# A change to a kernel

A Trainium2 kernel in raw Bass. Each change is traced through the code before it is run; then its result is given, and at the end why.

## The inputs

The reference program's inputs, by name, type and shape:

~~~text
dense_ctx: float32 [2048, 16]
ids: int32 [2048, 32]
tbl_0: float32 [1000, 128]
tbl_1: float32 [12500, 128]
tbl_2: float32 [1000, 128]
tbl_3: float32 [1000, 128]
tbl_4: float32 [1250, 128]
tbl_5: float32 [12500, 128]
tbl_6: float32 [125000, 128]
tbl_7: float32 [1000, 128]
tbl_8: float32 [1250, 128]
tbl_9: float32 [12500, 128]
tbl_10: float32 [1000, 128]
tbl_11: float32 [1000, 128]
tbl_12: float32 [1250, 128]
tbl_13: float32 [1000, 128]
tbl_14: float32 [12500, 128]
tbl_15: float32 [12500, 128]
tbl_16: float32 [1000, 128]
tbl_17: float32 [1000, 128]
tbl_18: float32 [12500, 128]
tbl_19: float32 [1000, 128]
tbl_20: float32 [1000, 128]
tbl_21: float32 [1000, 128]
tbl_22: float32 [1000, 128]
tbl_23: float32 [1000, 128]
tbl_24: float32 [1000, 128]
tbl_25: float32 [12500, 128]
tbl_26: float32 [12500, 128]
tbl_27: float32 [12500, 128]
tbl_28: float32 [1000, 128]
tbl_29: float32 [1000, 128]
tbl_30: float32 [1000, 128]
tbl_31: float32 [1000, 128]
W_top1: float32 [512, 512]
b_top1: float32 [512]
W_top2: float32 [512, 256]
b_top2: float32 [256]
W_top3: float32 [256, 1]
~~~

## The kernel

This version passes the check below.

~~~python
from contextlib import ExitStack
import concourse.bass as bass
from concourse import mybir
F32 = mybir.dt.float32
F32R = mybir.dt.float32r
I32 = mybir.dt.int32
ALU = mybir.AluOpType
ACT = mybir.ActivationFunctionType
P = 128
N_FEAT = 32
N_DENSE = 16
HALF = N_FEAT // 2
N_SEL = 12
SEL_ROWS = 1000
SEL_K = 8
SEL_P = SEL_ROWS // SEL_K
SEL_P16 = SEL_P // 16 * 16
K_HALF = SEL_K // 2
N_GATH = N_FEAT - N_SEL
CHUNK = 4
CHUNKS = [(c, min(CHUNK, N_GATH - c)) for c in range(0, N_GATH, CHUNK)]
NC = len(CHUNKS)
PAIR = 2 * P
UNITS = N_SEL // 2
UNIT_SLOTS = 3
RAW_SLOTS = 4
def feature_slots(shapes):
    small = [f for f in range(N_FEAT) if shapes[f][0] == SEL_ROWS]
    selected = small[:N_SEL]
    return selected, [f for f in range(N_FEAT) if f not in selected]
def weight_rows(slots):
    def pair(a, b):
        i, j = sorted((slots[a], slots[b]))
        return i * N_FEAT - i * (i + 1) // 2 + j - i - 1
    n_pairs = N_FEAT * (N_FEAT - 1) // 2
    rows = []
    for g in [8 * k + e + 2 * j for k in range(2) for e in range(2) for j in range(4)]:
        for f in range(N_FEAT):
            h = f - HALF
            if f < HALF:
                rows.append(pair(f, g + HALF))
            elif h < g:
                rows.append(pair(f, g + HALF))
            elif h > g:
                rows.append(pair(g, h))
            else:
                rows.append(n_pairs + g)
    return rows
def dlrm_tower(nc, dense, ids, ids_selected, tables_selected, tables_gathered,
               w1, b1, w2, b2, w3, identity, row_numbers, upper_mask, out):
    n_samples = ids.shape[0]
    n_tiles = n_samples // P
    n_pairs = n_tiles // 2
    last = n_pairs - 1
    h1_n, h2_n = w2.shape
    K1, K2, K3 = w1.shape[0] // P, h1_n // P, h2_n // P
    assert n_pairs >= 3 and (K1, K2, K3) == (4, 4, 2) and NC == 5 and UNITS == 6 and n_pairs >= 4
    with ExitStack() as ctx:
        def sb(name, shape, dt=F32):
            return ctx.enter_context(nc.sbuf_tensor(name, shape, dt))
        def psum(name, shape, dt=F32):
            return ctx.enter_context(nc.psum_tensor(name, shape, dt))
        def sem(name):
            return ctx.enter_context(nc.semaphore(name))
        rows_T = sb("rows_T", [P, 2, P, N_FEAT])
        table_hi = sb("table_hi", [P, N_SEL, SEL_K, P], F32R)
        table_lo = sb("table_lo", [P, N_SEL, SEL_K, P], F32R)
        gathered = sb("gathered", [P, 2, N_GATH, P])
        onehot = sb("onehot", [P, 2, K_HALF, 2, PAIR], F32R)
        id_rows = sb("id_rows", [P, UNIT_SLOTS, 2, PAIR], I32)
        tile_ids = sb("tile_ids", [P, n_tiles, N_GATH], I32)
        dense_sb = sb("dense_sb", [P, n_tiles, 2, N_DENSE])
        ident = sb("ident", [P, P])
        row_no = sb("row_no", [P, SEL_K])
        dense_now = sb("dense_now", [P, 2, N_DENSE])
        upper = sb("upper", [P, HALF // 2, HALF], I32)
        diagonal = sb("diagonal", [P, HALF // 2, HALF])
        pairs = sb("pairs", [P, 2, 2, HALF, N_FEAT])
        w1_sb = sb("w1_sb", [P, K1, h1_n])
        w2_sb = sb("w2_sb", [P, K2, h2_n])
        w3_sb = sb("w3_sb", [P, K3])
        b1_sb = sb("b1_sb", [P, K2])
        b2_sb = sb("b2_sb", [P, K3])
        x0 = sb("x0", [P, K1, PAIR])
        x1 = sb("x1", [P, K2, PAIR])
        x2 = sb("x2", [P, K3, PAIR])
        y_sb = sb("y_sb", [1, PAIR])
        raw_slots = [pairs[:, 0, :, :, :].rearrange("p h g f -> p (h g f)"),
                     pairs[:, 1, :, :, :].rearrange("p h g f -> p (h g f)"),
                     x0[:, :, :].rearrange("p k s -> p (k s)"),
                     x1[:, :, :].rearrange("p k s -> p (k s)")]
        def raw(f):
            return raw_slots[f % RAW_SLOTS]
        sel_ps = psum("sel_ps", [P, 2, 2, PAIR])
        gram_ps = psum("gram_ps", [P, 4 * 16 * N_FEAT])
        work_ps = psum("work_ps", [P, 2, CHUNK, P])
        chunk_bank = [0, 1, 0, 0, 1, 1, 1, 1, 1, 1]
        pairs_bank = [1, 0]
        def layer_ps(bank, n):
            return work_ps[:, bank, 2 * n:2 * n + 2, :].rearrange("p a s -> p (a s)")
        def blocks():
            return gram_ps[:, :].rearrange("p (s q g e) -> p q g e s", q=4, g=HALF, e=2)
        row_no_in = sem("row_no_in")
        ident_in = sem("ident_in")
        consts_in = sem("consts_in")
        weights_in = sem("weights_in")
        table_in = [sem(f"table_in{f}") for f in range(N_SEL)]
        id_row_in = [sem(f"id_row_in{s}") for s in range(UNIT_SLOTS)]
        first_ids_in = sem("first_ids_in")
        tile_ids_in = sem("tile_ids_in")
        chunk_in = [[sem(f"chunk_in{b}_{c}") for c in range(NC)] for b in range(2)]
        hi_ready = sem("hi_ready")
        table_ready = sem("table_ready")
        onehot_ready = sem("onehot_ready")
        onehot_used = sem("onehot_used")
        sel_moved = sem("sel_moved")
        chunk_turned = sem("chunk_turned")
        chunk_moved = sem("chunk_moved")
        gram_done = sem("gram_done")
        gram_read = sem("gram_read")
        pairs_merged = sem("pairs_merged")
        pairs_ready = sem("pairs_ready")
        x0_done = sem("x0_done")
        x0_ready = sem("x0_ready")
        x1_done = sem("x1_done")
        x1_ready = sem("x1_ready")
        x2_done = sem("x2_done")
        x2_ready = sem("x2_ready")
        y_done = sem("y_done")
        y_ready = sem("y_ready")
        out_stored = sem("out_stored")
        def at(i, o, per_pair, more=0):
            return i * per_pair + (o * per_pair + more)
        def known_first(i, o):
            return isinstance(i, int) and i + o == 0
        block = ctx.enter_context(nc.Block())
        @block.sync
        def _(sp):
            def load_id_rows(i, o, u):
                slot = u % UNIT_SLOTS
                if u >= UNIT_SLOTS:
                    sp.wait_ge(onehot_ready, at(i, o, 2 * UNITS, 2 * (u - UNIT_SLOTS + 1)))
                elif not known_first(i, o):
                    sp.wait_ge(onehot_ready, at(i, o - 1, 2 * UNITS, 2 * (u + UNITS - UNIT_SLOTS + 1)))
                rows = ids_selected[2 * u:2 * u + 2, bass.ds(at(i, o, PAIR), PAIR)]
                sp.dma_start(id_rows[:, slot, :, :], rows.unsqueeze(0).broadcast_to([P, 2, PAIR])
                             ).then_inc(id_row_in[slot], 16)
            def load_table(f):
                if f >= RAW_SLOTS:
                    sp.wait_ge(table_ready, f - RAW_SLOTS + 1)
                sp.dma_start(raw(f)[0:SEL_P16, :], tables_selected[f, 0:SEL_P16, :]).then_inc(table_in[f], 16)
                sp.dma_start(raw(f)[SEL_P16:SEL_P, :], tables_selected[f, SEL_P16:SEL_P, :]
                             ).then_inc(table_in[f], 16)
            sp.dma_start(row_no[:, :], row_numbers).then_inc(row_no_in, 16)
            load_id_rows(0, 0, 0)
            load_table(0)
            load_table(1)
            load_id_rows(0, 0, 1)
            load_table(2)
            sp.dma_start(ident[:, :], identity).then_inc(ident_in, 16)
            load_table(3)
            for u in range(2, UNITS):
                load_id_rows(0, 0, u)
                load_table(2 * u)
                load_table(2 * u + 1)
            for q in range(4):
                for e in range(2):
                    part = slice(32 * q + 16 * e, 32 * q + 16 * e + 16)
                    sp.dma_start(upper[part, :, :], upper_mask[0:16, e::2, :]).then_inc(consts_in, 16)
                    sp.dma_start(diagonal[part, :, :], identity[e:HALF:2, 0:HALF].unsqueeze(0).broadcast_to(
                        [16, HALF // 2, HALF])).then_inc(consts_in, 16)
                    sp.dma_start(dense_sb[part, :, :, :].rearrange("s t h k -> s (t h) k"),
                                 dense.rearrange("(t s q) k -> q s t k", s=16, q=4)[q]).then_inc(consts_in, 16)
            for src, dst in ((w1.rearrange("(k p) n -> p k n", p=P), w1_sb[:, :, :]),
                             (w2.rearrange("(k p) n -> p k n", p=P), w2_sb[:, :, :]),
                             (w3, w3_sb[:, :]), (b1, b1_sb[:, :]), (b2, b2_sb[:, :])):
                sp.dma_start(dst, src).then_inc(weights_in, 16)
            with sp.Fori(0, n_pairs - 1) as i:
                for u in range(UNITS):
                    load_id_rows(i, 1, u)
            sp.wait_ge(out_stored, n_pairs * 16)
        @block.gpsimd
        def _(pool):
            for p in range(n_pairs):
                for t in range(2):
                    if p == 0 and t == 0:
                        pool.wait_ge(first_ids_in, 16)
                    elif p == 0:
                        pool.wait_ge(tile_ids_in, 16)
                    for c, (first, n) in enumerate(CHUNKS):
                        if p > 0:
                            pool.wait_ge(chunk_turned, 2 * NC * (p - 1) + NC * t + c + 1)
                        pool.nop(nofuse=True)
                        for g in range(first, first + n):
                            slot_id = tile_ids[:, 2 * p + t, g:g + 1]
                            nc.gpsimd.indirect_dma_start(
                                gathered[:, t, g, :], None, tables_gathered[g],
                                bass.IndirectOffsetOnAxis(ap=slot_id, axis=0)).then_inc(chunk_in[t][c], 16)
        @block.tensor
        def _(pe):
            def turn(i, o, cc):
                t, c = divmod(cc, NC)
                first, n = CHUNKS[c]
                pe.wait_ge(chunk_in[t][c], at(i, o, 16 * n, 16 * n))
                if cc == 1 and not known_first(i, o):
                    pe.wait_ge(sel_moved, at(i, o, UNITS, 1))
                elif cc == 4 and known_first(i, o):
                    pe.wait_ge(chunk_moved, 2)
                elif cc == 4:
                    pe.wait_ge(x0_ready, at(i, o - 1, 2, 1))
                elif cc >= 2:
                    pe.wait_ge(chunk_moved, at(i, o, 2 * NC, 1 if cc == 2 else cc))
                for g in range(n):
                    last_op = nc.tensor.transpose(work_ps[:, chunk_bank[cc], g, :], gathered[:, t, first + g, :],
                                                  ident[:, :])
                last_op.then_inc(chunk_turned, 1)
            def select(i, o, u):
                for h in range(2):
                    pe.wait_ge(onehot_ready, at(i, o, 2 * UNITS, 2 * u + h + 1))
                    if h == 0 and u >= 2:
                        pe.wait_ge(sel_moved, at(i, o, UNITS, u - 1))
                    elif h == 0 and not known_first(i, o):
                        pe.wait_ge(sel_moved, at(i, o - 1, UNITS, UNITS + u - 1))
                    for e in range(2):
                        for kk in range(K_HALF):
                            k = h * K_HALF + kk
                            for part in (table_hi, table_lo):
                                last_op = nc.tensor.matmul(sel_ps[:, u % 2, e, :], part[0:SEL_P, 2 * u + e, k, :],
                                                           onehot[0:SEL_P, h, kk, e, :],
                                                           start=(e == 0 and k == 0 and part is table_hi),
                                                           stop=(e == 1 and k == SEL_K - 1 and part is table_lo))
                    last_op.then_inc(onehot_used, 1)
            def gram(i, o, t, h):
                if h == 0:
                    pe.wait_ge(chunk_moved, at(i, o, 2 * NC, NC * (t + 1)))
                if t == 0 and h == 0:
                    pe.wait_ge(sel_moved, at(i, o, UNITS, UNITS))
                if not (known_first(i, o) and t == 0 and h == 0):
                    pe.wait_ge(gram_read, at(i, o, 4, 2 * t + h))
                for s in range(P // 8):
                    first = P // 2 * h + 4 * s
                    rows = rows_T[:, t, first:first + 4, :].rearrange("p a g -> p (a g)")
                    last_op = nc.tensor.matmul(gram_ps[:, P * s:P * s + P], rows, rows, start=True, stop=True)
                last_op.then_inc(gram_done, 1)
            def turn_pairs(i, o, t, bank):
                pe.wait_ge(pairs_ready, at(i, o, 2, t + 1))
                for k in range(2):
                    for h in range(2):
                        g = HALF // 2 + 4 * k
                        last_op = nc.tensor.transpose(
                            work_ps[:, bank, 2 * k + h, :],
                            pairs[:, t, h, g:g + 4, :].rearrange("p g f -> p (g f)"), ident[:, :])
                last_op.then_inc(x0_done, 1)
            def layer3(i, o):
                pe.wait_ge(x2_ready, at(i, o, 1, 1))
                for k in range(K3):
                    last_op = nc.tensor.matmul(layer_ps(1, 0)[0:1, :], w3_sb[:, k:k + 1], x2[:, k, :],
                                               start=(k == 0), stop=(k == K3 - 1))
                last_op.then_inc(y_done, 1)
            def layer1(i, o, m):
                for n in range(2):
                    for k in range(K1):
                        first = (2 * m + n) * P
                        last_op = nc.tensor.matmul(layer_ps(0, n), w1_sb[:, k, first:first + P],
                                                   x0[:, k, :], start=(k == 0), stop=(k == K1 - 1))
                last_op.then_inc(x1_done, 1)
            def layer2(i, o):
                pe.wait_ge(x1_ready, at(i, o, 2, 2))
                for n in range(K3):
                    for k in range(K2):
                        last_op = nc.tensor.matmul(layer_ps(0, n), w2_sb[:, k, n * P:(n + 1) * P],
                                                   x1[:, k, :], start=(k == 0), stop=(k == K2 - 1))
                last_op.then_inc(x2_done, 1)
            def to_first_gram(i, o):
                turn(i, o, 0)
                turn(i, o, 1)
                select(i, o, 2)
                turn(i, o, 2)
                pe.wait_ge(chunk_moved, at(i, o, 2 * NC, 2))
                turn_pairs(i, o - 1, 0, pairs_bank[0])
                select(i, o, 3)
                turn(i, o, 3)
                select(i, o, 4)
                turn(i, o, 4)
                pe.wait_ge(chunk_moved, at(i, o, 2 * NC, 4))
                turn_pairs(i, o - 1, 1, pairs_bank[1])
                select(i, o, 5)
                turn(i, o, 5)
                pe.wait_ge(x0_ready, at(i, o - 1, 2, 2))
                layer1(i, o - 1, 0)
                turn(i, o, 6)
                gram(i, o, 0, 0)
                turn(i, o, 7)
                pe.wait_ge(x1_ready, at(i, o - 1, 2, 1))
                layer1(i, o - 1, 1)
                gram(i, o, 0, 1)
                turn(i, o, 8)
            for u in range(UNITS):
                pe.wait_ge(table_ready, 2 * u + 2)
                select(0, 0, u)
                if u == 1:
                    pe.wait_ge(ident_in, 16)
                for cc in ((), (0,), (1, 2), (3, 4), (5,), (6, 7))[u]:
                    turn(0, 0, cc)
            turn(0, 0, 8)
            gram(0, 0, 0, 0)
            select(0, 1, 0)
            gram(0, 0, 0, 1)
            turn(0, 0, 9)
            gram(0, 0, 1, 0)
            select(0, 1, 1)
            gram(0, 0, 1, 1)
            pe.wait_ge(weights_in, 80)
            with pe.Fori(0, n_pairs - 2) as i:
                to_first_gram(i, 1)
                select(i, 2, 0)
                turn(i, 1, 9)
                layer2(i, 0)
                gram(i, 1, 1, 0)
                select(i, 2, 1)
                layer3(i, 0)
                gram(i, 1, 1, 1)
            def layer1_tile(t):
                for n in range(K2):
                    for k in range(K1):
                        last_op = nc.tensor.matmul(work_ps[:, t, n, :], w1_sb[:, k, n * P:(n + 1) * P],
                                                   x0[:, k, t * P:(t + 1) * P],
                                                   start=(k == 0), stop=(k == K1 - 1))
                last_op.then_inc(x1_done, 1)
            def layer2_tile(t):
                pe.wait_ge(x1_ready, 2 * last + t + 1)
                for n in range(K3):
                    for k in range(K2):
                        last_op = nc.tensor.matmul(work_ps[:, t, n, :], w2_sb[:, k, n * P:(n + 1) * P],
                                                   x1[:, k, t * P:(t + 1) * P],
                                                   start=(k == 0), stop=(k == K2 - 1))
                last_op.then_inc(x2_done, 1)
            def layer3_tile(t):
                pe.wait_ge(x2_ready, last + t + 1)
                for k in range(K3):
                    last_op = nc.tensor.matmul(work_ps[0:1, t, K3, :], w3_sb[:, k:k + 1],
                                               x2[:, k, t * P:(t + 1) * P],
                                               start=(k == 0), stop=(k == K3 - 1))
                last_op.then_inc(y_done, 1)
            to_first_gram(0, last)
            turn(0, last, 9)
            layer2(0, last - 1)
            gram(0, last, 1, 0)
            layer3(0, last - 1)
            turn_pairs(0, last, 0, 0)
            gram(0, last, 1, 1)
            pe.wait_ge(x0_ready, 2 * last + 1)
            layer1_tile(0)
            pe.wait_ge(y_ready, last)
            turn_pairs(0, last, 1, 1)
            pe.wait_ge(x0_ready, 2 * last + 2)
            layer1_tile(1)
            layer2_tile(0)
            layer2_tile(1)
            layer3_tile(0)
            layer3_tile(1)
        @block.scalar
        def _(act):
            def move_chunk(i, o, cc):
                t, c = divmod(cc, NC)
                first, n = CHUNKS[c]
                act.wait_ge(chunk_turned, at(i, o, 2 * NC, cc + 1))
                nc.scalar.activation(
                    rows_T[:, t, :, N_SEL + first:N_SEL + first + n],
                    work_ps[:, chunk_bank[cc], 0:n, :].rearrange("p f s -> p s f"), ACT.Copy).then_inc(chunk_moved, 1)
            def move_unit(i, o, u):
                if u == 0 and not known_first(i, o):
                    act.wait_ge(gram_done, at(i, o, 4))
                act.wait_ge(onehot_used, at(i, o, 2 * UNITS, 2 * u + 2))
                nc.scalar.activation(rows_T[:, :, :, 2 * u:2 * u + 2].rearrange("p t s e -> p (t s) e"),
                                     sel_ps[:, u % 2, :, :].rearrange("p e s -> p s e"), ACT.Copy
                                     ).then_inc(sel_moved, 1)
            def move_x0(i, o, t, bank):
                act.wait_ge(x0_done, at(i, o, 2, t + 1))
                for e in range(2):
                    last_op = nc.scalar.activation(
                        x0[:, e::2, t * P:(t + 1) * P].rearrange("p k (r s) -> p k r s", s=16),
                        work_ps[:, bank, :, :].rearrange("p (k h) (q e s) -> p k h q e s", k=2, q=4, e=2)[
                            :, :, :, :, e, :].rearrange("p k h q s -> p k (h q) s"), ACT.Copy)
                last_op.then_inc(x0_ready, 1)
            def move_x1(i, o, m):
                act.wait_ge(x1_done, at(i, o, 2, m + 1))
                for n in range(2 * m, 2 * m + 2):
                    last_op = nc.scalar.activation(x1[:, n, :], layer_ps(0, n % 2), ACT.Relu,
                                                   bias=b1_sb[:, n:n + 1])
                last_op.then_inc(x1_ready, 1)
            def move_x2(i, o):
                act.wait_ge(x2_done, at(i, o, 1, 1))
                for n in range(K3):
                    last_op = nc.scalar.activation(x2[:, n, :], layer_ps(0, n), ACT.Relu,
                                                   bias=b2_sb[:, n:n + 1])
                last_op.then_inc(x2_ready, 1)
            def move_y(i, o):
                act.wait_ge(y_done, at(i, o, 1, 1))
                if not known_first(i, o):
                    act.wait_ge(out_stored, at(i, o, 16))
                nc.scalar.activation(y_sb[:, :].rearrange("p (r s q) -> p r q s", q=4, s=16),
                                     layer_ps(1, 0)[0:1, :].rearrange("p (r q s) -> p r q s", q=4, s=16),
                                     ACT.Copy).then_inc(y_ready, 1)
                act.wait_ge(y_ready, at(i, o, 1, 1))
                act.dma_start(out[:, bass.ds(at(i, o, PAIR), PAIR)], y_sb[:, :]).then_inc(out_stored, 16)
            def step(i, o):
                move_chunk(i, o, 0)
                move_chunk(i, o, 1)
                move_unit(i, o, 2)
                move_chunk(i, o, 2)
                move_x0(i, o - 1, 0, pairs_bank[0])
                move_unit(i, o, 3)
                move_chunk(i, o, 3)
                move_unit(i, o, 4)
                move_chunk(i, o, 4)
                move_x0(i, o - 1, 1, pairs_bank[1])
                move_unit(i, o, 5)
                move_chunk(i, o, 5)
                move_x1(i, o - 1, 0)
                move_chunk(i, o, 6)
                move_chunk(i, o, 7)
                move_x1(i, o - 1, 1)
                move_chunk(i, o, 8)
                move_chunk(i, o, 9)
                move_x2(i, o - 1)
            def step_and_next(i, o):
                step(i, o)
                move_y(i, o - 1)
                move_unit(i, o + 1, 0)
                move_unit(i, o + 1, 1)
            act.dma_start(tile_ids[:, 0, :], ids[0:P, :]).then_inc(first_ids_in, 16)
            act.dma_start(tile_ids[:, 1:, :], ids[P:, :].rearrange("(t p) g -> p t g", p=P)
                          ).then_inc(tile_ids_in, 16)
            def split_table(f):
                act.wait_ge(table_in[f], 32)
                nc.scalar.activation(table_hi[0:SEL_P, f, :, :].rearrange("p k d -> p (k d)"),
                                     raw(f)[0:SEL_P, :], ACT.Copy).then_inc(hi_ready, 1)
            split_table(0)
            split_table(1)
            for u in range(UNITS):
                if u + 1 < UNITS:
                    split_table(2 * u + 2)
                    split_table(2 * u + 3)
                move_unit(0, 0, u)
                for cc in ((), (0,), (1, 2), (3, 4), (5,), (6, 7))[u]:
                    move_chunk(0, 0, cc)
            move_chunk(0, 0, 8)
            move_chunk(0, 0, 9)
            move_unit(0, 1, 0)
            move_unit(0, 1, 1)
            act.wait_ge(weights_in, 80)
            step_and_next(0, 1)
            with act.Fori(0, n_pairs - 3) as i:
                step_and_next(i, 2)
            step(0, last)
            def move_x1_tile(t):
                act.wait_ge(x1_done, 2 * last + t + 1)
                for n in range(K2):
                    last_op = nc.scalar.activation(x1[:, n, t * P:(t + 1) * P], work_ps[:, t, n, :],
                                                   ACT.Relu, bias=b1_sb[:, n:n + 1])
                last_op.then_inc(x1_ready, 1)
            def move_x2_tile(t):
                act.wait_ge(x2_done, last + t + 1)
                for n in range(K3):
                    last_op = nc.scalar.activation(x2[:, n, t * P:(t + 1) * P], work_ps[:, t, n, :],
                                                   ACT.Relu, bias=b2_sb[:, n:n + 1])
                last_op.then_inc(x2_ready, 1)
            def move_y_tile(t):
                act.wait_ge(y_done, last + t + 1)
                if t == 0:
                    act.wait_ge(out_stored, 16 * last)
                nc.scalar.activation(
                    y_sb[:, t * P:(t + 1) * P].rearrange("p (r s q) -> p r q s", q=4, s=16),
                    work_ps[0:1, t, K3, :].rearrange("p (r q s) -> p r q s", q=4, s=16), ACT.Copy
                ).then_inc(y_ready, 1)
            move_y(0, last - 1)
            move_x0(0, last, 0, 0)
            move_x0(0, last, 1, 1)
            move_x1_tile(0)
            move_x1_tile(1)
            move_x2_tile(0)
            move_x2_tile(1)
            move_y_tile(0)
            move_y_tile(1)
            act.wait_ge(y_ready, last + 2)
            act.dma_start(out[:, last * PAIR:n_samples], y_sb[:, :]).then_inc(out_stored, 16)
        @block.vector
        def _(dve):
            def compare(i, o, u):
                slot = u % UNIT_SLOTS
                dve.wait_ge(id_row_in[slot], at(i, o, 16 * UNITS // UNIT_SLOTS, 16 * (u // UNIT_SLOTS + 1)))
                for h in range(2):
                    if not (known_first(i, o) and u == 0):
                        dve.wait_ge(onehot_used, at(i, o, 2 * UNITS, 2 * u + h - 1))
                    for kk in range(K_HALF):
                        k = h * K_HALF + kk
                        last_op = nc.vector.tensor_scalar(onehot[:, h, kk, :, :].rearrange("p e s -> p (e s)"),
                                                          id_rows[:, slot, :, :].rearrange("p e s -> p (e s)"),
                                                          row_no[:, k:k + 1], None, ALU.is_equal)
                    last_op.then_inc(onehot_ready, 1)
            def turn_gram(i, o, t, h):
                dve.wait_ge(gram_done, at(i, o, 4, 2 * t + h + 1))
                for q in range(4):
                    quadrant = slice(32 * q, 32 * q + 32)
                    last_op = nc.vector.transpose(pairs[quadrant, t, h, :, :], blocks()[quadrant, q, :, :, :])
                last_op.then_inc(gram_read, 1)
            def merge_pairs(i, o, t):
                dve.wait_ge(gram_read, at(i, o, 4, 2 * t + 2))
                dve.nop(nofuse=True)
                nc.vector.tensor_copy(dense_now[:, :, :].rearrange("p h k -> p (h k)"),
                                      dense_sb[:, bass.ds(at(i, o, 2, t), 1), :, :].rearrange("p t h k -> p (t h k)"))
                lower_half = pairs[:, t, :, HALF // 2:, HALF:]
                nc.vector.copy_predicated(lower_half, upper[:, :, :].unsqueeze(1).broadcast_to([P, 2, HALF // 2, HALF]),
                                          pairs[:, t, :, 0:HALF // 2, 0:HALF]).then_inc(pairs_merged, 1)
                dve.wait_ge(pairs_merged, at(i, o, 2, t + 1))
                dve.nop(nofuse=True)
                nc.vector.copy_predicated(
                    lower_half,
                    diagonal[:, :, :].bitcast(I32).unsqueeze(1).broadcast_to([P, 2, HALF // 2, HALF]),
                    dense_now[:, :, :].unsqueeze(2).broadcast_to([P, 2, HALF // 2, HALF])).then_inc(pairs_ready, 1)
            def split_table(f):
                dve.wait_ge(hi_ready, f + 1)
                nc.vector.tensor_tensor(table_lo[0:SEL_P, f, :, :].rearrange("p k d -> p (k d)"),
                                        raw(f)[0:SEL_P, :],
                                        table_hi[0:SEL_P, f, :, :].rearrange("p k d -> p (k d)").bitcast(F32),
                                        ALU.subtract).then_inc(table_ready, 1)
            def to_first_gram(i, o):
                turn_gram(i, o - 1, 1, 1)
                compare(i, o, 3)
                merge_pairs(i, o - 1, 1)
                compare(i, o, 4)
                compare(i, o, 5)
            def grams_and_next(i, o):
                compare(i, o + 1, 0)
                turn_gram(i, o, 0, 0)
                turn_gram(i, o, 0, 1)
                merge_pairs(i, o, 0)
                compare(i, o + 1, 1)
                turn_gram(i, o, 1, 0)
                compare(i, o + 1, 2)
            dve.wait_ge(row_no_in, 16)
            compare(0, 0, 0)
            split_table(0)
            split_table(1)
            for u in range(1, UNITS):
                split_table(2 * u)
                split_table(2 * u + 1)
                compare(0, 0, u)
            dve.wait_ge(consts_in, 384)
            grams_and_next(0, 0)
            with dve.Fori(0, n_pairs - 2) as i:
                to_first_gram(i, 1)
                grams_and_next(i, 1)
            to_first_gram(0, last)
            turn_gram(0, last, 0, 0)
            turn_gram(0, last, 0, 1)
            merge_pairs(0, last, 0)
            turn_gram(0, last, 1, 0)
            turn_gram(0, last, 1, 1)
            merge_pairs(0, last, 1)
def kernel(**inputs):
    import numpy as np
    import concourse.bacc as bacc
    from concourse.bass_utils import run_bass_kernel_spmd
    tables = [np.asarray(inputs[f"tbl_{f}"]) for f in range(N_FEAT)]
    selected, gathered = feature_slots([t.shape for t in tables])
    ids = np.asarray(inputs["ids"])
    arrays = {
        "dense": np.asarray(inputs["dense_ctx"]),
        "ids": ids[:, gathered],
        "ids_selected": ids[:, selected].T,
        "tables_selected": np.stack([tables[f].reshape(SEL_P, SEL_K * P) for f in selected]),
        **{f"table_{f}": tables[f] for f in gathered},
        "w1": np.asarray(inputs["W_top1"])[weight_rows(selected + gathered)],
        "b1": np.asarray(inputs["b_top1"]).reshape(-1, P).T,
        "w2": np.asarray(inputs["W_top2"]),
        "b2": np.asarray(inputs["b_top2"]).reshape(-1, P).T,
        "w3": np.asarray(inputs["W_top3"]).reshape(-1, P).T,
        "identity": np.eye(P, dtype=np.float32),
        "row_numbers": np.arange(P * SEL_K, dtype=np.float32).reshape(P, SEL_K),
        "upper_mask": np.tile(np.triu(np.ones((HALF, HALF), np.int32), 1), (P, 1, 1)),
    }
    arrays = {name: np.ascontiguousarray(a) for name, a in arrays.items()}
    nc = bacc.Bacc("TRN2", target_bir_lowering=False, num_devices=1)
    dram = {name: nc.dram_tensor(name, a.shape, mybir.dt.from_np(a.dtype), kind="ExternalInput").ap()
            for name, a in arrays.items()}
    n_samples = ids.shape[0]
    out = nc.dram_tensor("out", (1, n_samples), F32, kind="ExternalOutput").ap()
    dlrm_tower(nc, dram["dense"], dram["ids"], dram["ids_selected"], dram["tables_selected"],
               [dram[f"table_{f}"] for f in gathered], dram["w1"], dram["b1"], dram["w2"], dram["b2"],
               dram["w3"], dram["identity"], dram["row_numbers"], dram["upper_mask"], out)
    result = run_bass_kernel_spmd(nc, [arrays], core_ids=[0])
    return result.results[0]["out"].reshape(n_samples, 1)
~~~

## The check

Each version is built for the chip and then run in the instruction-level simulator with its race detector on. The run must end, and the outputs must be finite and agree with the reference within bounds. A version can fail by a data race, a semaphore race, a deadlock, NaN or inf, wrong values, a read of memory that it has not written, or a refusal by the build. The simulator fills memory that was never written with NaN and refuses most reads of bytes that still belong to an earlier tile.

## Change 1, to the kernel above

~~~diff
--- before.py
+++ after.py
@@ -22,6 +22,7 @@
 NC = len(CHUNKS)
 PAIR = 2 * P
 UNITS = N_SEL // 2
+BURST = 5
 UNIT_SLOTS = 3
 RAW_SLOTS = 4
 def feature_slots(shapes):
@@ -181,6 +182,7 @@
             sp.wait_ge(out_stored, n_pairs * 16)
         @block.gpsimd
         def _(pool):
+            issued = 0
             for p in range(n_pairs):
                 for t in range(2):
                     if p == 0 and t == 0:
@@ -196,6 +198,10 @@
                             nc.gpsimd.indirect_dma_start(
                                 gathered[:, t, g, :], None, tables_gathered[g],
                                 bass.IndirectOffsetOnAxis(ap=slot_id, axis=0)).then_inc(chunk_in[t][c], 16)
+                            issued += 1
+                            if p > 0 and issued % BURST == 0 and g > first:
+                                pool.wait_ge(chunk_in[t][c], 16 * n * p + 16 * (g - first))
+                                pool.nop(nofuse=True)
         @block.tensor
         def _(pe):
             def turn(i, o, cc):
~~~

### Trace

1. Hunks, in order.
- Hunk 1 adds the constant `BURST = 5`. It touches no memory.
- Hunk 2 sets `issued = 0`, a Python counter used while the Pool stream is built.
- Hunk 3 raises `issued` after each `indirect_dma_start`. When `p > 0 and issued % BURST == 0 and g > first`, it adds `pool.wait_ge(chunk_in[t][c], 16 * n * p + 16 * (g - first))` and a nop. It touches the semaphores `chunk_in[t][c]`, with no buffer, bank or shape changed.

2. Which gathers get the wait? `N_GATH` is 32 - 12 = 20 and `CHUNK` is 4, so `CHUNKS` is (0,4), (4,4), (8,4), (12,4), (16,4), with n = 4 everywhere. Each tile issues 20 gathers, a multiple of 5, so `issued % 5 == 0` falls at g = 4, 9, 14 and 19 in every tile. At g = 4, `first` is 4 and `g > first` is false. The waits stand in chunk 2 (g - first = 1), chunk 3 (2) and chunk 4 (3), for both t, in every pair from p = 1.

3. Values, first trip with waits (p = 1, t = 0).
- Chunk 2: after g = 8 and g = 9 are issued, Pool waits for `chunk_in[0][2]` >= 64 + 16 = 80.
- Chunk 3: after g = 12, 13, 14, the wait is for 64 + 32 = 96.
- Chunk 4: after g = 16 to 19, the wait is for 64 + 48 = 112.
- A middle trip, p = 2, gives 144, 160 and 176. The last trip gives 64·last plus 16, 32 and 48.

4. Could Pool wait for ever? The semaphore is at 64p once the earlier pairs have landed. In chunk 2, two gathers are already issued, so it reaches 64p + 32, above 64p + 16. Chunk 3 reaches 64p + 48 against 64p + 32, and chunk 4 reaches 64p + 64 against 64p + 48. These gathers need nothing later from Pool, so every wait is satisfiable. PE's `chunk_turned` increments do not depend on a gather behind the stalled one in a circular way, since the stalled wait needs only DMAs in flight. There is no deadlock.

5. Is the base 64p settled before the new chunk starts? For p > 0 Pool first does `pool.wait_ge(chunk_turned, 2 * NC * (p - 1) + NC * t + c + 1)`. `turn` had waited on `chunk_in[t][c]` for `at(i, o, 16 * n, 16 * n)`, which is 64p for the previous pair, before its transposes. So exactly 64p is present, every earlier increment has arrived, and `gathered[:, t, g, :]` has been read. Reuse of the buffer stays ordered.

6. Which increments meet the new wait? In chunk 2 at p = 1, the gathers g = 8 and g = 9 both add 16 to `chunk_in[0][2]`, and nothing waits between them. The threshold 80 is 16 above the base while 32 may arrive. It can be met by g = 8 alone, by g = 9 alone, or by part of each. The Trainium skill's DMA page says that the 16 engines finish independently, each posting its own +1, and that a shared semaphore with two DMAs in flight can pass a wait before the earlier one has landed. It also says that two DMAs on one engine or queue are not ordered. Placing both on the Pool queue therefore does not close the question.

7. Does some other line order g = 8 before g = 9? Pool runs them back to back. The nop at the head of the chunk is before both, and the `chunk_turned` wait also precedes both. No wait separates them. The same gap holds at g = 12, 13, 14, where threshold +32 stands against +48 outstanding, and at g = 16 to 19, where it is +48 against +64. Each new wait is a partial count over concurrent increments, so the finding is a semaphore race.

8. Do the other waits on these semaphores have this form? PE waits for 64p + 64, the full sum of the four gathers, which no subset can meet. `table_in[f]` is waited at 32, its full sum. `consts_in` is waited at 24·16 = 384 and `weights_in` at 5·16 = 80, both full. Only the new waits stop short of the full sum.

9. Does the ambiguity spoil data? Nothing on Pool reads `gathered`, and PE still waits for the full count before `turn`. Values stay right and no data race arises. The nop and the semaphore wait are legal on Pool, and no memory is added.

10. Weighing. The values, liveness and buffers hold. The partial wait is present whenever p >= 1, and `n_pairs >= 4` is asserted, so it is certainly reached, first at p = 1, t = 0, g = 9. Forecast: the check reports a wait on `chunk_in[0][2]` that different DMA increments can meet. The remaining doubt is whether the detector treats Pool-queue DMAs as ordered.

Verdict before the run: it fails with a semaphore race (chance of passing: 14 in 100).

### Result

The version failed with a semaphore race.

~~~text
SemaphoreRace: Pool (I-355) waits for semaphore $123 chunk_in0_2 >= 80, which can be met by Pool (I-350) (incremented it to 80) and also by Pool (I-353) (incremented it to 96): on hardware the wait may pass after either.
~~~

## Trying a fix

Step 6 found it: Pool's wait for `chunk_in[0][2]` >= 80 at p = 1 stands behind g = 8 (I-350, to 80) and g = 9 (I-353, to 96). The threshold must include the gather just issued; the one expression also serves chunks 3 and 4.

~~~diff
--- before.py
+++ after.py
@@ -201,5 +201,5 @@
                             issued += 1
                             if p > 0 and issued % BURST == 0 and g > first:
-                                pool.wait_ge(chunk_in[t][c], 16 * n * p + 16 * (g - first))
+                                pool.wait_ge(chunk_in[t][c], 16 * n * p + 16 * (g - first + 1))
                                 pool.nop(nofuse=True)
         @block.tensor
~~~

At p = 1 the waits become 96, 112 and 128 for chunks 2, 3 and 4, each equal to everything issued on its semaphore so far. Later gathers are issued after the wait, so their increments cannot meet it. The counted gathers are already in flight, so no deadlock arises, and the full-count waits in `turn` are unchanged. The burst throttle stays, now including the newest gather. The small remaining risk is a second fault hidden by the first. Chance of passing: 95 in 100.

The patched version passed the check.

The patched version passed, in the simulator and not on a chip. The run confirms that thresholds of 96, 112 and 128 at p = 1 name one complete set of gathers each. It tested one expression, which serves chunks 2, 3 and 4 alike. The patch cures the fault. It gives up the overlap of the newest gather with Pool's next issue, which the change had left open. The code shows no other place to mend.

## Why change 1 failed

Where the increments are those of DMAs in flight, a wait for at least a count is safe only if each increment that it leaves out is ordered after the wait or after the increments that it counts. The Trainium skill's DMA page supplies the rest: sharing a queue does not order a later DMA's writes after an earlier one's, and nothing orders the 16 engines against each other, so neither gather's increments surely come last. Before the change only PE waited on `chunk_in`, for the full count, and `chunk_turned` held back the next pair.

By the code, a chip would not be harmed. The failing wait only throttles Pool, its threshold is always reached, no Pool instruction reads `gathered`, and PE still waits for all four gathers (not run on a chip).

The trace in hindsight. The forecast was right, and by the real cause. Steps 6 and 7 decided it, and both hold. Step 8 leaves out `id_row_in`, whose slots take two loads per pair. Each later load there waits for `onehot_ready`, so only one is in flight at a time. The failing result settles the doubt in step 10: the detector does not treat these Pool-queue DMAs as ordered. The patched version agrees, since raising the threshold to all that was issued was enough.

To carry over. When a change adds a wait on a semaphore that several in-flight DMAs increment, compare the threshold with the sum of all increments that can be issued before the wait passes; if it is less and no wait separates the DMAs, their shared queue does not make the partial count name one of them.
